# Moving most probability transposes from the tensor engine to VectorE blocks plus a DRAM exchange, with scores three steps ahead and per-phase weight reloads

A Trainium2 kernel in Tile, reviewed for correctness before it was run.

## The reference

~~~python
import numpy as np
import jax
import jax.numpy as jnp
def _softmax(x, axis=-1):
    return jax.nn.softmax(x, axis=axis)
def _gelu(x):
    return jax.nn.gelu(x, approximate=True)
def _silu(x):
    return jax.nn.silu(x)
def _sigmoid(x):
    return jax.nn.sigmoid(x)
def _layernorm(x, axis=-1, eps=1e-05):
    m = jnp.mean(x, axis=axis, keepdims=True)
    v = jnp.var(x, axis=axis, keepdims=True)
    return (x - m) / jnp.sqrt(v + eps)
def _scatter_add(tgt, idx, src, axis=0):
    return tgt.at[idx].add(src)
def _segment_sum(src, seg, n):
    return jax.ops.segment_sum(src, seg, n)
kernel_name = 'mk_recurrent_d1_jaxref_r8_f6554f'
def setup_inputs(seed: int=0):
    np.random.seed(seed)
    _w = jnp.asarray
    def _L0_attn_setup():
        import jax, jax.numpy as jnp
        import numpy as np
        B, L, D = (2, 256, 256)
        H, G, E = (16, 4, 128)
        KV = H // G
        OUT = D
        key = jax.random.key(seed)
        ks = jax.random.split(key, 12)
        s_in = 1.0 / np.sqrt(D)
        s_o = 1.0 / np.sqrt(H * E)
        return {'x': jax.random.normal(ks[0], (B, L, D), jnp.float32), 'Wq': jax.random.normal(ks[1], (D, H * E), jnp.float32) * s_in, 'bq': jnp.zeros((H * E,), jnp.float32), 'Wk': jax.random.normal(ks[2], (D, KV * E), jnp.float32) * s_in, 'bk': jnp.zeros((KV * E,), jnp.float32), 'Wv': jax.random.normal(ks[3], (D, KV * E), jnp.float32) * s_in, 'bv': jnp.zeros((KV * E,), jnp.float32), 'Wo': jax.random.normal(ks[4], (H * E, OUT), jnp.float32) * s_o, 'bo': jnp.zeros((OUT,), jnp.float32), 'gamma': jnp.ones((OUT,), jnp.float32), 'beta': jnp.zeros((OUT,), jnp.float32)}
    _L0_attn_in = _L0_attn_setup()
    def _L0_ffn_setup():
        import jax, jax.numpy as jnp
        import numpy as np
        HIDDEN = 256
        INTER = 1024
        BATCH, LOCAL_SEQ = (2, 512)
        key = jax.random.key(seed)
        k1, k2, k3 = jax.random.split(key, 3)
        h_shard = jax.random.normal(k1, (BATCH, LOCAL_SEQ, HIDDEN), dtype=jnp.float32)
        w_gate_up = jax.random.normal(k2, (2 * INTER, HIDDEN), dtype=jnp.float32) * 0.02
        w_down = jax.random.normal(k3, (HIDDEN, INTER), dtype=jnp.float32) * 0.02
        return {'h_shard': h_shard, 'w_gate_up': w_gate_up, 'w_down': w_down}
    _L0_ffn_in = _L0_ffn_setup()
    _d = {'L0_attn_x': _L0_attn_in['x'], 'L0_attn_Wq': _L0_attn_in['Wq'], 'L0_attn_bq': _L0_attn_in['bq'], 'L0_attn_Wk': _L0_attn_in['Wk'], 'L0_attn_bk': _L0_attn_in['bk'], 'L0_attn_Wv': _L0_attn_in['Wv'], 'L0_attn_bv': _L0_attn_in['bv'], 'L0_attn_Wo': _L0_attn_in['Wo'], 'L0_attn_bo': _L0_attn_in['bo'], 'L0_attn_gamma': _L0_attn_in['gamma'], 'L0_attn_beta': _L0_attn_in['beta'], 'L0_ffn_w_gate_up': _L0_ffn_in['w_gate_up'], 'L0_ffn_w_down': _L0_ffn_in['w_down']}
    _x0 = _d['L0_attn_x']
    _d['L0_attn_x'] = jax.random.normal(jax.random.fold_in(jax.random.key(seed), 1), (4, 512, 256), dtype=_x0.dtype)
    del _x0
    return _d
def reference(L0_attn_x, L0_attn_Wq, L0_attn_bq, L0_attn_Wk, L0_attn_bk, L0_attn_Wv, L0_attn_bv, L0_attn_Wo, L0_attn_bo, L0_attn_gamma, L0_attn_beta, L0_ffn_w_gate_up, L0_ffn_w_down):
    def _L0_attn_ref(x, Wq, bq, Wk, bk, Wv, bv, Wo, bo, gamma, beta):
        import jax, jax.numpy as jnp
        import numpy as np
        B, L, D = (2, 256, 256)
        H, G, E = (16, 4, 128)
        KV = H // G
        OUT = D
        b, l, _ = x.shape
        Q = (x @ Wq + bq).reshape(b, l, H, E)
        K = (x @ Wk + bk).reshape(b, l, KV, E)
        V = (x @ Wv + bv).reshape(b, l, KV, E)
        K = jnp.broadcast_to(K[:, :, None, :, :], (b, l, G, KV, E)).reshape(b, l, H, E)
        V = jnp.broadcast_to(V[:, :, None, :, :], (b, l, G, KV, E)).reshape(b, l, H, E)
        scores = jnp.einsum('blhe,bmhe->bhlm', Q, K) / np.sqrt(E).astype(np.float32)
        mask = jnp.triu(jnp.ones((l, l), jnp.float32), k=1) * -1000000000.0
        attn = jax.nn.softmax(scores + mask[None, None, :, :], axis=-1)
        ctx = jnp.einsum('bhlm,bmhe->blhe', attn, V).reshape(b, l, H * E)
        y = jax.nn.gelu(ctx @ Wo + bo, approximate=False)
        r = x + y
        mu = jnp.mean(r, axis=-1, keepdims=True)
        var = jnp.var(r, axis=-1, keepdims=True)
        return (r - mu) * jax.lax.rsqrt(var + 1e-05) * gamma + beta
    def _L0_ffn_ref(h_shard, w_gate_up, w_down):
        import jax, jax.numpy as jnp
        import numpy as np
        HIDDEN = 256
        INTER = 1024
        BATCH, LOCAL_SEQ = (2, 512)
        batch, local_seq, hidden = h_shard.shape
        gate_up = jnp.einsum('bsh,oh->bso', h_shard, w_gate_up)
        gate, up = jnp.split(gate_up, 2, axis=-1)
        h = jax.nn.silu(gate) * up
        out = jnp.einsum('bsi,hi->bsh', h, w_down)
        return out
    x = L0_attn_x
    xn = _layernorm(x, axis=-1)
    s = _L0_attn_ref(xn, L0_attn_Wq, L0_attn_bq, L0_attn_Wk, L0_attn_bk, L0_attn_Wv, L0_attn_bv, L0_attn_Wo, L0_attn_bo, L0_attn_gamma, L0_attn_beta)
    g = _silu(_L0_ffn_ref(xn, L0_ffn_w_gate_up, L0_ffn_w_down))
    x = x + s * g
    return x
_drawn_inputs = setup_inputs
def setup_inputs(seed=0):
    import zlib
    import numpy as np
    out = dict(_drawn_inputs(seed))
    spreads = {'L0_attn_bq': (0.0, 0.8),
     'L0_attn_bk': (0.0, 0.8),
     'L0_attn_bv': (0.0, 0.8),
     'L0_attn_bo': (0.0, 0.8),
     'L0_attn_gamma': (1.0, 0.6),
     'L0_attn_beta': (0.0, 0.8)}
    factors = {'L0_attn_Wq': 8.0,
     'L0_attn_Wk': 8.0,
     'L0_attn_Wv': 8.0,
     'L0_attn_Wo': 8.0,
     'L0_ffn_w_gate_up': 2.798}
    for name, (base, spread) in spreads.items():
        noise = np.random.default_rng([zlib.crc32(name.encode()), seed]).standard_normal(out[name].shape)
        drawn = base * np.exp(spread * noise) if base else spread * noise
        out[name] = jnp.asarray(drawn.astype(out[name].dtype))
    for name, factor in factors.items():
        out[name] = (out[name] * factor).astype(out[name].dtype)
    return out
~~~

## The kernel before

This version passed the check below.

~~~python
import math
from contextlib import ExitStack, contextmanager, nullcontext
import concourse.bass as bass
import concourse.tile as tile
from concourse import mybir
from concourse.bass import ds, ts
from concourse.masks import make_identity
from concourse._compat import with_exitstack
F32 = mybir.dt.float32
F32R = mybir.dt.float32r
AF = mybir.ActivationFunctionType
ALU = mybir.AluOpType
PSUM = bass.MemoryType.PSUM
DRAM = bass.MemoryType.DRAM
P = 128
EPS = 1e-5
S = 32
MASK = -1e9
HIGHEST = 3.4028235e38
TUNE = {'a0': 0.119, 'a1': 0.3, 's0': 0.673, 's1': 0.335, 't0': 0.293, 't1': 0.231, 'w0': 0.519, 'w1': 0.5, 'o0': -0.076, 'o1': 0.537, 'gelu_at': (0, 1), 'gelu_pos': 0.0, 'fin_g': 1, 'fin_pos': 0.616, 'gelu_behind': 'ctx', 'qd': (1, 2, 1, 0), 'l0': 0.295, 'l1': 0.095, 'l2': 0.234, 'end': {'tab': -1.229, 'T1': 0.136, 'W1': 0.362, 'T0': 0.1, 'W0': 1.019, 'Ob': 0.072, 'Obs': 0.05, 'O1': 0.6, 'O1s': 0, 'O0': 1.0199999999999998, 'key': 'ctx', 'keyb': 'pT', 'G3': 0.1, 'F3': 0.101, 'Gb': 0.5, 'Fb': 0.65, 'vec': True}}
@with_exitstack
def kernel_body(
    ctx: ExitStack,
    tc: tile.TileContext,
    x: bass.AP,
    wq: bass.AP,
    bqT: bass.AP,
    wk: bass.AP,
    bkT: bass.AP,
    wv: bass.AP,
    bvT: bass.AP,
    wo: bass.AP,
    bo: bass.AP,
    gamma: bass.AP,
    beta: bass.AP,
    wguT: bass.AP,
    wdT: bass.AP,
    out: bass.AP,
):
    nc = tc.nc
    B, L, D = x.shape
    E = bqT.shape[0]
    H = bqT.shape[1]
    KV = bkT.shape[1]
    G = H // KV
    INTER = wdT.shape[0]
    NT = L // P
    ND = D // P
    NI = INTER // P
    assert E == P and L == 512 and KV * E == 512 and G == 4 and ND == 2
    SCALE = 1.0 / math.sqrt(E)
    const = ctx.enter_context(tc.tile_pool(name="const", bufs=1))
    work = ctx.enter_context(tc.tile_pool(name="work", bufs=2))
    psum = ctx.enter_context(tc.tile_pool(name="psum", bufs=2, space=PSUM))
    dram = ctx.enter_context(tc.tile_pool(name="dram", bufs=1, space=DRAM))
    latest = {}
    @contextmanager
    def behind(*keys):
        with ExitStack() as stack:
            for k in keys:
                for ins in latest[k]:
                    stack.enter_context(tc.issue_after(ins.ins))
            yield
    def pair(tag, bufs, name, n=512):
        return work.tile([P, 2, n], F32R, tag=tag, bufs=bufs, name=name)
    def split_psum(dst, src, bias=None):
        hi, lo = dst[:, 0], dst[:, 1]
        if bias is None:
            first = nc.scalar.copy(hi, src)
            second = nc.vector.tensor_tensor(lo, src, hi.bitcast(F32), ALU.subtract)
        else:
            first = nc.scalar.activation(hi, src, AF.Identity, bias=bias)
            second = nc.vector.scalar_tensor_tensor(lo, src, bias, hi.bitcast(F32), ALU.add, ALU.subtract)
        return first, second
    def product(out_ap, lhs, rhs, first, last, **kw):
        nc.tensor.matmul(out_ap, lhs[0], rhs[0], start=first, stop=False, **kw)
        nc.tensor.matmul(out_ap, lhs[0], rhs[1], start=False, stop=False, **kw)
        nc.tensor.matmul(out_ap, lhs[1], rhs[0], start=False, stop=last, **kw)
    mhalf = const.tile([P, NT], F32, name="mhalf")
    nc.gpsimd.memset(mhalf, -0.5)
    warm = const.tile([P, 1], F32, name="warm")
    nc.scalar.activation(warm, mhalf[:, 0:1], AF.Silu)
    def split_sbuf(dst, src, hi_on, lo_on):
        if hi_on is nc.scalar:
            nc.scalar.copy(dst[0], src)
        else:
            hi_on.tensor_scalar(dst[0], src, 1.0, 1.0, ALU.mult, ALU.mult)
        lo_on.tensor_tensor(dst[1], src, dst[0].bitcast(F32), ALU.subtract)
    def load_w(name, views, hi_on=None, lo_on=None):
        st = work.tile([P, 1024], F32, tag="stage", bufs=2, name=f"st_{name}")
        at = 0
        for v in views:
            n = math.prod(v.shape[1:])
            dst = st[:, ds(at, n)]
            if len(v.shape) == 3:
                dst = dst.rearrange("p (a n) -> p a n", a=v.shape[1])
            nc.sync.dma_start(dst, v)
            at += n
        w = work.tile([P, 2, 1024], F32R, tag="w", bufs=10, name=f"w_{name}")
        n = 512
        for k in range(1024 // n):
            split_sbuf(
                (w[:, 0, ts(k, n)], w[:, 1, ts(k, n)]), st[:, ts(k, n)], hi_on or nc.gpsimd, lo_on or nc.gpsimd
            )
        return w
    p_tiles = [const.tile([P, NT, L], F32, name=f"p{k}") for k in range(2)]
    def clear(p, n):
        for t in range(NT - 1):
            nc.gpsimd.memset(p[:, t, ds(n - P + (t + 1) * S, P - (t + 1) * S)], 0.0)
    def load_x(b):
        if b < 2:
            t = work.tile([P, NT, D], F32, tag="xT", bufs=2, name=f"x_{b}")
        else:
            t = p_tiles[0][:, ts(b - 2, 2)].rearrange("p a n -> p (a n)").rearrange("p (t d) -> p t d", d=D)
        if b > 0:
            nc.sync.dma_start(t, x[b].rearrange("(t p) d -> p t d", p=P))
        return t
    gu_v = wguT.rearrange("(c p) (u f) -> c p u f", p=P, u=2)
    wd_v = wdT.rearrange("(f p) n -> p f n", p=P)
    wq_v = wq.rearrange("(c p) (r g e) -> c g p r e", p=P, r=G, g=KV)
    wo_v = wo.rearrange("(r g e) n -> g e r n", r=G, g=KV)
    xs = {0: load_x(0)}
    st_first = work.tile([P, ND, 2, 2, P], F32, tag="stage", bufs=2, name="st_gu0")
    def load_first(f):
        for c in range(ND):
            nc.sync.dma_start(st_first[:, c, :, f], gu_v[c][:, :, ts(f, P)])
    for t in range(0, NT, 2):
        for k in range(2):
            nc.sync.dma_start(xs[0][:, t + k], x[0, ts(t + k, P)])
        load_first(t // 2)
    w_first = work.tile([P, 2, 1024], F32R, tag="w", bufs=10, name="w_gu0")
    def split_first(f, lo_on=None):
        v = w_first.rearrange("p s (c u f n) -> p s c u f n", c=ND, u=2, f=2)
        for c in range(ND):
            split_sbuf((v[:, 0, c, :, f], v[:, 1, c, :, f]), st_first[:, c, :, f], nc.scalar, lo_on or nc.gpsimd)
    ident = const.tile([P, P], F32, name="ident")
    make_identity(nc, ident)
    warm_up = psum.tile([P, P], F32, tag="y0", bufs=1, name="warm_up")
    for _ in range(16):
        nc.tensor.transpose(warm_up, ident, ident)
    mv = const.tile([P, B, NT, 2], F32, name="mv")
    rstd = const.tile([P, B, NT], F32, name="rstd")
    def moments(dst, src, name):
        st = work.tile([P, nc.vector.BN_STATS_DIM], F32, tag="st", bufs=4, name=name)
        nc.vector.bn_stats(st, src)
        nc.vector.bn_aggr(dst, st)
    def inverse_root(dst, var):
        nc.vector.tensor_scalar(dst, var, EPS, 1.0, ALU.add, ALU.mult)
        nc.gpsimd.tensor_tensor(dst, dst, mhalf[:, : dst.shape[1]], ALU.pow)
    def stats(b, t0, t1):
        for t in range(t0, t1):
            moments(mv[:, b, t], xs[b][:, t], f"st_{b}_{t}")
        inverse_root(rstd[:, b, t0:t1], mv[:, b, t0:t1, 1])
    xT_dram = [dram.tile([P, ND, 2, L], F32, tag=f"xT{b}", name=f"xT_dram_{b}") for b in range(B)]
    fin_dram = [dram.tile([P, NT, 3, D], F32, tag=f"fin{b}", name=f"fin_dram_{b}") for b in range(B)]
    def normed(b, t):
        xn = work.tile([P, D], F32, tag="xn", bufs=2, name=f"xn_{b}_{t}")
        nc.vector.tensor_scalar(
            xn, xs[b][:, t], mv[:, b, t, 0:1], rstd[:, b, t : t + 1], ALU.subtract, ALU.mult
        )
        nc.sync.dma_start(fin_dram[b][:, t, 0], xn)
        return xn
    xT = {}
    def transposed(b, t):
        if t == 0:
            xT[b] = [pair("pt", 4, f"xT_{b}_{c}") for c in range(ND)]
        xn = [normed(b, t), normed(b, t + 1)]
        pt = psum.tile([P, ND, 2, P], F32, tag="t", bufs=2, name=f"pxt_{b}_{t}")
        for c in range(ND):
            for k in range(2):
                nc.tensor.transpose(pt[:, c, k], xn[k][:, ts(c, P)], ident)
        for c in range(ND):
            dst = xT[b][c][:, :, ds(t * P, 2 * P)]
            latest["xT"] = split_psum(dst, pt[:, c].rearrange("p k q -> p (k q)"))
        if t + 2 == NT:
            for c in range(ND):
                nc.sync.dma_start(xT_dram[b][:, c], xT[b][c].bitcast(F32))
    def reload(b):
        xT[b] = [pair("xT", 2, f"xT_{b}_{c}_again") for c in range(ND)]
        for c in range(ND):
            nc.sync.dma_start(xT[b][c].bitcast(F32), xT_dram[b][:, c])
    def x_pair(b, c):
        return xT[b][c][:, 0], xT[b][c][:, 1]
    stats(0, 0, 1)
    stats(0, 1, 2)
    stats(0, 2, 3)
    stats(0, 3, 4)
    transposed(0, 0)
    split_first(0)
    transposed(0, 2)
    split_first(1)
    wgu = [w_first]
    mask = const.tile([P, L], F32, name="mask")
    nc.gpsimd.memset(mask, 0.0)
    for r in range(G):
        nc.gpsimd.affine_select(
            out=mask[ts(r, S), ds(L - S, S)],
            in_=mask[ts(r, S), ds(L - S, S)],
            compare_op=ALU.is_ge,
            fill=MASK / SCALE,
            base=0,
            pattern=[[-1, S]],
            channel_multiplier=1,
        )
    for s in range(1, 4):
        with behind("xT"):
            wgu.append(
                load_w(
                    f"gu{s}",
                    [gu_v[c][:, :, ts(s, 256)] for c in range(ND)],
                    nc.scalar,
                    nc.gpsimd if s == 2 else nc.vector,
                )
            )
    for b in range(1, B):
        xs[b] = load_x(b)
    wd = [load_w(f"d{s}", [wd_v[:, ts(s, 4)]]) for s in range(2)]
    bq_sb = const.tile([P, H], F32, name="bq_sb")
    bk_sb = const.tile([P, KV], F32, name="bk_sb")
    bv_sb = const.tile([P, KV], F32, name="bv_sb")
    bo_sb = const.tile([P, D], F32, name="bo_sb")
    gb_sb = work.tile([P, 2, D], F32, tag="q0", bufs=2, name="gb_sb")
    gamma_sb, beta_sb = gb_sb[:, 0], gb_sb[:, 1]
    nc.sync.dma_start(gamma_sb, gamma.partition_broadcast(P))
    nc.sync.dma_start(beta_sb, beta.partition_broadcast(P))
    nc.sync.dma_start(bk_sb, bkT)
    nc.sync.dma_start(bq_sb, bqT)
    nc.sync.dma_start(bv_sb, bvT)
    nc.sync.dma_start(bo_sb, bo.partition_broadcast(P))
    ff_tags = [("s", 2), ("s", 2), ("t", 2), ("t", 2), ("mm", 1), ("c", 1)]
    def h_tiles(b):
        if b % 2 == 0 or b + 1 == B:
            for k in range(2 if b % 2 == 0 else 1):
                t = work.tile([P, G, 2, L], F32R, tag="q", bufs=2, name=f"hq_{b}_{k}")
                yield from (t[:, r] for r in range(G))
        else:
            yield from (pair("k", 4, f"hk_{b}_{k}") for k in range(4))
        if b % 2:
            yield from (pair("v", 5, f"hv_{b}_{k}") for k in range(4))
    n_ff = 0
    places = None
    inner = {}
    def gate_up(b, f):
        nonlocal n_ff, places
        ps = []
        w = wgu[f // 2]
        for u in range(2):
            tags = ff_tags if b + 1 < B else ff_tags[:4]
            tag, bufs = tags[n_ff % len(tags)]
            n_ff += 1
            ps.append(psum.tile([P, L], F32, tag=tag, bufs=bufs, name=f"pg_{b}_{f}_{u}"))
        parts = 2 if (b, f) == (0, 0) else 1
        n = L // parts
        for m in range(parts):
            for u in range(2):
                for c in range(ND):
                    at = c * 512 + u * 256 + (f % 2) * P
                    hi, lo = x_pair(b, c)
                    product(
                        ps[u][:, ts(m, n)],
                        (w[:, 0, ds(at, P)], w[:, 1, ds(at, P)]),
                        (hi[:, ts(m, n)], lo[:, ts(m, n)]),
                        m == 0 and c == 0,
                        c == ND - 1,
                        skip_group_check=parts > 1,
                    )
        h = work.tile([P, L], F32, tag="ctx", bufs=2, name=f"h_{b}_{f}")
        nc.scalar.activation(h, ps[0], AF.Silu)
        nc.vector.tensor_tensor(h, h, ps[1], ALU.mult)
        if f == 0:
            places = h_tiles(b)
        hT = next(places)
        nc.scalar.copy(hT[:, 0], h)
        nc.vector.tensor_tensor(hT[:, 1], h, hT[:, 0].bitcast(F32), ALU.subtract)
        inner[b, f] = hT
    def down(b, t):
        pd = psum.tile([P, D], F32, tag=f"y{t % 2}", bufs=1, name=f"pd_{b}_{t}")
        for f in range(NI):
            hT = inner[b, f][:, :, ts(t, P)]
            w = wd[f // 4][:, :, ts(f % 4, D)]
            product(pd, (hT[:, 0], hT[:, 1]), (w[:, 0], w[:, 1]), f == 0, f == NI - 1)
        g = work.tile([P, 3, D], F32, tag="gate", bufs=2, name=f"gate_{b}_{t}")
        latest.setdefault("gate", []).append(nc.scalar.activation(g[:, 0], pd, AF.Silu))
        eng = nc.gpsimd if b + 1 < B else nc.vector
        eng.tensor_tensor(g[:, 1], g[:, 0], gamma_sb, ALU.mult)
        eng.tensor_tensor(g[:, 2], g[:, 0], beta_sb, ALU.mult)
        eng.tensor_tensor(g[:, 2], g[:, 2], xs[b][:, t], ALU.add)
        nc.sync.dma_start(fin_dram[b][:, t, 1:], g[:, 1:])
    kT, vv, qT, probs, pT, ctxT = {}, {}, {}, {}, {}, {}
    wqs, wos = {}, {}
    q0, k0 = {}, {}
    banks = ["mm", "c"]
    def free_bank():
        banks.append(banks.pop(0))
        return banks[-1]
    def whole(dst, t):
        nc.gpsimd.tensor_tensor(dst, t[:, 0].bitcast(F32), t[:, 1].bitcast(F32), ALU.add)
    def keys(b, g):
        pk = psum.tile([P, L], F32, tag=free_bank(), bufs=1, name=f"pk_{b}_{g}")
        for c in range(ND):
            at = c * 512 + g * E
            product(pk, (wk_sb[:, 0, ds(at, E)], wk_sb[:, 1, ds(at, E)]), x_pair(b, c), c == 0, c == ND - 1)
        k = pair("k", 4, f"kT_{b}_{g}")
        split_psum(k, pk, bk_sb[:, g : g + 1])
        kT[b, g] = k
        k0[b, g] = work.tile([P, P], F32, tag="k0", bufs=2, name=f"k0_{b}_{g}")
        whole(k0[b, g], k[:, :, :P])
    def values(b, t):
        pv = psum.tile([P, KV * E], F32, tag=free_bank(), bufs=1, name=f"pv_{b}_{t}")
        for c in range(ND):
            xp = x_pair(b, c)
            product(
                pv,
                (xp[0][:, ts(t, P)], xp[1][:, ts(t, P)]),
                (wv_sb[:, 0, ts(c, 512)], wv_sb[:, 1, ts(c, 512)]),
                c == 0,
                c == ND - 1,
            )
        v = pair("v", 5, f"v_{b}_{t}")
        split_psum(v, pv)
        vv[b, t] = v
    def queries(b, g, r):
        h = r * KV + g
        pq = psum.tile([P, L], F32, tag=free_bank(), bufs=1, name=f"pq_{b}_{h}")
        w = wqs[g]
        for c in range(ND):
            at = c * 512 + r * E
            product(pq, (w[:, 0, ds(at, E)], w[:, 1, ds(at, E)]), x_pair(b, c), c == 0, c == ND - 1)
        if r == 0:
            qT[b, g] = work.tile([P, 2, L // S, G, S], F32R, tag="q", bufs=2, name=f"qT_{b}_{g}")
            q0[b, g] = work.tile([P, NT, G, S], F32, tag="q0", bufs=2, name=f"q0_{b}_{g}")
        q = qT[b, g][:, :, :, r]
        split_psum(q, pq.rearrange("p (t n) -> p t n", n=S), bq_sb[:, h : h + 1])
        whole(q0[b, g][:, :, r], q[:, :, :NT])
    def scores(b, g, i, t):
        n = (i + 1) * P
        seen = i * P + (t + 1) * S
        k = kT[b, g]
        if t == 0:
            if (b, g, i) in steps[-3:]:
                p = work.tile([P, NT, n], F32, tag="w", bufs=10, name=f"p_{b}_{g}_{i}")
                clear(p, n)
            else:
                p = p_tiles[steps.index((b, g, i)) % 2][:, :, L - n :]
            least = work.tile([P, NT], F32, tag="least", bufs=3, name=f"least_{b}_{g}_{i}")
            total = work.tile([P, NT], F32, tag="total", bufs=3, name=f"total_{b}_{g}_{i}")
            probs[b, g, i] = p, least, total
        p, least, total = probs[b, g, i]
        r = t
        ps = psum.tile([P, L], F32, tag="s", bufs=2, name=f"ps_{b}_{g}_{i}_{t}")
        if i == 0:
            q = q0[b, g][:, t].rearrange("p r n -> p (r n)")
            nc.tensor.matmul(ps[:, :seen], q, k0[b, g][:, :seen], start=True, stop=True)
        else:
            q = qT[b, g][:, :, i * NT + t].rearrange("p s r n -> p s (r n)")
            product(
                ps[:, :seen],
                (q[:, 0], q[:, 1]),
                (k[:, 0, :seen], k[:, 1, :seen]),
                True,
                True,
            )
        pr = p[:, t, :seen]
        nc.vector.tensor_tensor_reduce(
            pr,
            ps[:, :seen],
            mask[:, L - seen :],
            scale=-SCALE,
            scalar=HIGHEST,
            op0=ALU.add,
            op1=ALU.min,
            accum_out=least[:, r : r + 1],
        )
        with behind("gate") if (b, g, i) == (0, 0, 0) else nullcontext():
            exp = nc.scalar.activation(
                pr,
                pr,
                AF.Exp,
                bias=least[:, r : r + 1],
                scale=-1.0,
                accum_out=total[:, r : r + 1],
            )
        if r == 0:
            latest["exp"] = []
        latest["exp"].append(exp)
        if (b, g) == (B - 1, KV - 1):
            latest[f"exp{i}"] = latest["exp"]
        latest["dve"] = [nc.vector.reciprocal(total[:, r : r + 1], total[:, r : r + 1])]
        latest["pool"] = [nc.gpsimd.tensor_scalar(pr, pr, total[:, r : r + 1], 1.0, ALU.mult, ALU.mult)]
    def transposed_probs(b, g, i, j):
        p = probs[b, g, i][0]
        pt = psum.tile([P, G, NT, S], F32, tag="t", bufs=2, name=f"pt_{b}_{g}_{i}_{j}")
        for t in range(NT):
            nc.tensor.transpose(pt[:, :, t], p[:, t, ts(j, P)], ident)
        t = pair("pt", 4, f"pT_{b}_{g}_{i}_{j}")
        latest["pT"] = split_psum(t, pt.rearrange("p r t n -> p (r t n)"))[:1]
        pT[b, g, i, j] = t
    def weighted(b, g, i, j):
        if j == 0:
            tag = "mm" if (b, g, i) == steps[-1] else "c"
            ctxT[b, g, i] = psum.tile([P, G * P], F32, tag=tag, bufs=1, name=f"pc_{b}_{g}_{i}")
        pc = ctxT[b, g, i]
        t = pT.pop((b, g, i, j))
        v = vv[b, j][:, :, ts(g, E)]
        product(pc, (v[:, 0], v[:, 1]), (t[:, 0], t[:, 1]), j == 0, j == i)
        if j == i:
            c = pair("stage" if (b, g, i) == steps[-1] else "ctx", 2, f"ctxT_{b}_{g}_{i}")
            latest["ctx"] = split_psum(c, pc, bv_sb[:, g : g + 1])[:1]
            ctxT[b, g, i] = c
    acc, ys = {}, {}
    mv2 = const.tile([P, B, NT, 2], F32, name="mv2")
    def projected(b, g, i, r):
        first = g == 0 and r == 0 and i < 2
        if first:
            acc[b, i] = psum.tile([P, 2, D], F32, tag=f"y{i}", bufs=1, name=f"py_{b}_{i}")
        py = acc[b, i % 2][:, i // 2]
        c = ctxT[b, g, i]
        product(
            py,
            (c[:, 0, ts(r, P)], c[:, 1, ts(r, P)]),
            (wos[g][:, 0, ts(r, D)], wos[g][:, 1, ts(r, D)]),
            first,
            g == KV - 1 and r == G - 1,
            skip_group_check=True,
        )
        if g == KV - 1 and r == G - 1:
            if b not in ys:
                ys[b] = work.tile([P, NT, D], F32, tag="stage", bufs=2, name=f"y_{b}")
            nc.vector.tensor_tensor(ys[b][:, i], py, bo_sb, ALU.add)
    def activated(b, tiles):
        t0, t1 = min(tiles), max(tiles) + 1
        nc.scalar.activation(ys[b][:, t0:t1], ys[b][:, t0:t1], AF.Gelu)
    fin = {}
    def load_fin(b, t, tag="gate"):
        fin[b, t] = work.tile([P, 3, D], F32, tag=tag, bufs=2, name=f"fin_{b}_{t}")
        nc.sync.dma_start(fin[b, t], fin_dram[b][:, t])
    def finished(b, t, last):
        y = ys[b][:, t]
        f = fin.pop((b, t))
        (nc.vector if last else nc.gpsimd).tensor_tensor(y, y, f[:, 0], ALU.add)
        moments(mv2[:, b, t], y, f"st2_{b}_{t}")
        rs = work.tile([P, 1], F32, tag="rs2", name=f"rs2_{b}_{t}")
        inverse_root(rs, mv2[:, b, t, 1:2])
        nc.vector.scalar_tensor_tensor(y, y, mv2[:, b, t, 0:1], f[:, 1], ALU.subtract, ALU.mult)
        nc.vector.scalar_tensor_tensor(y, y, rs, f[:, 2], ALU.mult, ALU.add)
        nc.sync.dma_start(out[b].rearrange("(t p) d -> t p d", p=P)[t], y)
    for b in range(1, B):
        with behind("xT"):
            stats(b, 0, NT)
    wk_sb = load_w("k", [wk.rearrange("(c p) n -> p c n", p=P)])
    wv_sb = load_w("v", [wv.rearrange("(c p) n -> p c n", p=P)])
    def load_group(g, half=None):
        if half != 1:
            wqs[g] = load_w(f"q{g}", [wq_v[c, g] for c in range(ND)])
        if half != 0:
            wos[g] = load_w(f"o{g}", [wo_v[g]])
    load_group(0)
    steps = []
    for b in range(B):
        for g in range(KV):
            order = range(NT)
            if (b, g) == (B - 1, KV - 1):
                order = reversed(order)
            steps += [(b, g, i) for i in order]
    for b in range(B):
        for f in range(NI):
            gate_up(b, f)
            if b > 0 and f < NT:
                down(b - 1, f)
            if b + 1 < B:
                if f in (3, 5):
                    transposed(b + 1, f - 3)
                if b + 2 == B and f == NI - 1:
                    reload(0)
            elif f == 1:
                keys(0, 0)
            elif f < 2:
                pass
            elif f < 6:
                queries(0, 0, f - 2)
            elif f == 6:
                values(0, 0)
            else:
                keys(0, 1)
    for t in range(NT):
        down(B - 1, t)
    for p in p_tiles:
        clear(p, L)
    for r in range(G):
        scores(0, 0, 0, r)
        if r > 1:
            keys(0, r)
    values(0, 1)
    banks = ["mm"]
    load_group(1)
    def ahead(b, g, n):
        if g == 0 and n + 1 < NT and (b, n) != (0, 0):
            yield values, (b, n + 1)
        dist = TUNE.get("qd", (1, 1, 1, 1))
        mine = range(sum(dist[:n]), sum(dist[: n + 1]))
        if g + 1 < KV:
            for r in mine:
                yield queries, (b, g + 1, r)
        elif b + 1 < B:
            if n == 0:
                reload(b + 1)
            yield keys, (b + 1, n)
            for r in mine:
                yield queries, (b + 1, 0, r)
            if n == NT - 1:
                yield values, (b + 1, 0)
    def load_group_behind(g, half):
        with behind("pool"):
            load_group(g, half)
    def finished_behind(b, t):
        with behind("pool", "dve"):
            finished(b, t, False)
    def activated_behind(b, tiles):
        with behind(TUNE.get("gelu_behind", "ctx")):
            activated(b, tiles)
    for s, (b, g, i) in enumerate(steps[:-2]):
        n = s % NT
        chunks = []
        for m, (f, a) in enumerate(ahead(b, g, n)):
            pos = TUNE.get("a0", 0.01) + TUNE.get("a1", 0.3) * m
            chunks.append((min(pos, -1.0) if f is queries and n == NT - 1 else pos, f, a))
        for r in range(G):
            if s + 4 < len(steps):
                chunks.append((TUNE.get("s0", 0.05) + TUNE.get("s1", 0.17) * r, scores, steps[s + 1] + (r,)))
            elif s + 4 == len(steps):
                for m in range(1, 4):
                    chunks.append((TUNE.get("l0", 0.05) + TUNE.get("l1", 0.17) * r + TUNE.get("l2", 0.1) * m, scores, steps[s + m] + (r,)))
        for j in range(i + 1):
            chunks.append((TUNE.get("t0", 0.2) + TUNE.get("t1", 0.4) * j / (i + 1), transposed_probs, (b, g, i, j)))
            chunks.append((TUNE.get("w0", 0.45) + TUNE.get("w1", 0.5) * j / (i + 1), weighted, (b, g, i, j)))
        if s > 0:
            for r in range(G):
                chunks.append((TUNE.get("o0", 0.1) + TUNE.get("o1", 0.12) * r, projected, steps[s - 1] + (r,)))
        if b > 0:
            if (g, n) == TUNE.get("gelu_at", (0, NT - 1)):
                chunks.append((TUNE.get("gelu_pos", 0.0), activated_behind, (b - 1, range(NT))))
                chunks.append((0.2, load_fin, (b - 1, 0)))
            elif g == TUNE.get("fin_g", 1):
                if n + 1 < NT:
                    chunks.append((0.2, load_fin, (b - 1, n + 1)))
                chunks.append((TUNE.get("fin_pos", 0.7), finished_behind, (b - 1, n)))
        if b == 0 and g + 2 < KV and n in (1, 2):
            chunks.append((0.9, load_group_behind, (g + 2, n - 1)))
        for _, f, a in sorted(chunks, key=lambda c: c[0]):
            f(*a)
    third, before, s1, s0 = steps[-4:]
    for m, st in enumerate((third, before, s1, s0)):
        load_fin(B - 1, st[2], ("gate", "xT")[m // 2])
    def table():
        with behind(*(f"exp{i}" for i in range(NT))):
            nc.scalar.activation(warm, mhalf[:, 0:1], AF.Gelu)
    def activated_last(t, key):
        with behind(key):
            activated(B - 1, [t])
    E_ = TUNE.get("end", {})
    chunks = [(E_.get("tab", -1.0), table, ())]
    for j in range(s1[2] + 1):
        chunks.append((E_.get("T1", 0.0), transposed_probs, s1 + (j,)))
        chunks.append((E_.get("W1", 0.3), weighted, s1 + (j,)))
    for j in range(s0[2] + 1):
        chunks.append((E_.get("T0", 0.1), transposed_probs, s0 + (j,)))
        chunks.append((E_.get("W0", 0.4), weighted, s0 + (j,)))
    for r in range(G):
        chunks.append((E_.get("Ob", 0.2) + E_.get("Obs", 0.05) * r, projected, before + (r,)))
        chunks.append((E_.get("O1", 0.6) + E_.get("O1s", 0.0) * r, projected, s1 + (r,)))
        chunks.append((E_.get("O0", 0.7), projected, s0 + (r,)))
    key = E_.get("key", "exp0")
    chunks.append((E_.get("G3", 0.15), activated_last, (third[2], key)))
    chunks.append((E_.get("F3", 0.16), finished, (B - 1, third[2], False)))
    chunks.append((E_.get("Gb", 0.5), activated_last, (before[2], E_.get("keyb", "exp0"))))
    chunks.append((E_.get("Fb", 0.65), finished, (B - 1, before[2], False)))
    for _, f, a in sorted(chunks, key=lambda c: c[0]):
        f(*a)
    for _, _, t in (s1, s0):
        activated(B - 1, [t])
        finished(B - 1, t, E_.get("vec", True) or t == s0[2])
def kernel(
    L0_attn_x,
    L0_attn_Wq,
    L0_attn_bq,
    L0_attn_Wk,
    L0_attn_bk,
    L0_attn_Wv,
    L0_attn_bv,
    L0_attn_Wo,
    L0_attn_bo,
    L0_attn_gamma,
    L0_attn_beta,
    L0_ffn_w_gate_up,
    L0_ffn_w_down,
):
    import numpy as _np
    import concourse.bacc as _bacc
    from concourse.bass_utils import run_bass_kernel_spmd as _run
    given = {
        "x": L0_attn_x,
        "wq": L0_attn_Wq,
        "bqT": _np.asarray(L0_attn_bq).reshape(-1, P).T,
        "wk": L0_attn_Wk,
        "bkT": _np.asarray(L0_attn_bk).reshape(-1, P).T,
        "wv": L0_attn_Wv,
        "bvT": _np.asarray(L0_attn_bv).reshape(-1, P).T,
        "wo": L0_attn_Wo,
        "bo": L0_attn_bo,
        "gamma": L0_attn_gamma,
        "beta": L0_attn_beta,
        "wguT": _np.asarray(L0_ffn_w_gate_up).T,
        "wdT": _np.asarray(L0_ffn_w_down).T,
    }
    nc = _bacc.Bacc("TRN2", target_bir_lowering=False, num_devices=1, dynamic_dma_scratch_size=1024)
    arrays, args = {}, []
    for name, a in given.items():
        a = _np.ascontiguousarray(a)
        arrays[f"in_{name}_dram"] = a
        args.append(
            nc.dram_tensor(f"in_{name}_dram", a.shape, mybir.dt.from_np(a.dtype), kind="ExternalInput").ap()
        )
    shape = arrays["in_x_dram"].shape
    args.append(nc.dram_tensor("out_0_dram", shape, F32, kind="ExternalOutput").ap())
    with tile.TileContext(nc, schedule_with_timeline_sim=True) as tc:
        kernel_body(tc, *args)
    r = _run(nc, [arrays], core_ids=[0])
    return r.results[0]["out_0_dram"]
~~~

## The change

The change takes the transposes of the softmax probabilities off TensorE for most steps. VectorE transposes 32×32 blocks, and a round trip through a DRAM tile puts the blocks on their final partitions. Scores now run `AHEAD = 3` steps in front of their use, so the DMA latency is hidden. To free slots of tag `"w"` for the new buffers, the split query and output weights are saved to DRAM once and reloaded for each phase of the later batches.

~~~diff
--- before.py
+++ after.py
@@ -15,8 +15,9 @@
 P = 128
 EPS = 1e-5
 S = 32
 MASK = -1e9
+AHEAD = 3
 HIGHEST = 3.4028235e38
 TUNE = {'a0': 0.119, 'a1': 0.3, 's0': 0.673, 's1': 0.335, 't0': 0.293, 't1': 0.231, 'w0': 0.519, 'w1': 0.5, 'o0': -0.076, 'o1': 0.537, 'gelu_at': (0, 1), 'gelu_pos': 0.0, 'fin_g': 1, 'fin_pos': 0.616, 'gelu_behind': 'ctx', 'qd': (1, 2, 1, 0), 'l0': 0.295, 'l1': 0.095, 'l2': 0.234, 'end': {'tab': -1.229, 'T1': 0.136, 'W1': 0.362, 'T0': 0.1, 'W0': 1.019, 'Ob': 0.072, 'Obs': 0.05, 'O1': 0.6, 'O1s': 0, 'O0': 1.0199999999999998, 'key': 'ctx', 'keyb': 'pT', 'G3': 0.1, 'F3': 0.101, 'Gb': 0.5, 'Fb': 0.65, 'vec': True}}
 @with_exitstack
 def kernel_body(
@@ -152,8 +153,9 @@
             moments(mv[:, b, t], xs[b][:, t], f"st_{b}_{t}")
         inverse_root(rstd[:, b, t0:t1], mv[:, b, t0:t1, 1])
     xT_dram = [dram.tile([P, ND, 2, L], F32, tag=f"xT{b}", name=f"xT_dram_{b}") for b in range(B)]
     fin_dram = [dram.tile([P, NT, 3, D], F32, tag=f"fin{b}", name=f"fin_dram_{b}") for b in range(B)]
+    w_dram = {(k, g): dram.tile([P, 2, 1024], F32, tag=f"w{k}{g}", name=f"w_dram_{k}{g}") for k in "qo" for g in range(KV)}
     def normed(b, t):
         xn = work.tile([P, D], F32, tag="xn", bufs=2, name=f"xn_{b}_{t}")
         nc.vector.tensor_scalar(
             xn, xs[b][:, t], mv[:, b, t, 0:1], rstd[:, b, t : t + 1], ALU.subtract, ALU.mult
@@ -321,9 +323,9 @@
         vv[b, t] = v
     def queries(b, g, r):
         h = r * KV + g
         pq = psum.tile([P, L], F32, tag=free_bank(), bufs=1, name=f"pq_{b}_{h}")
-        w = wqs[g]
+        w = wqs[b * KV + g]
         for c in range(ND):
             at = c * 512 + r * E
             product(pq, (w[:, 0, ds(at, E)], w[:, 1, ds(at, E)]), x_pair(b, c), c == 0, c == ND - 1)
         if r == 0:
@@ -386,9 +388,33 @@
         if (b, g) == (B - 1, KV - 1):
             latest[f"exp{i}"] = latest["exp"]
         latest["dve"] = [nc.vector.reciprocal(total[:, r : r + 1], total[:, r : r + 1])]
         latest["pool"] = [nc.gpsimd.tensor_scalar(pr, pr, total[:, r : r + 1], 1.0, ALU.mult, ALU.mult)]
+        if moved(b, g, i):
+            if t == 0:
+                turned[b, g, i] = work.tile([P, NT, i + 1, NT, S], F32, tag="w", bufs=10, name=f"pu_{b}_{g}_{i}")
+            u = turned[b, g, i]
+            nc.vector.transpose(u[:, :, :, t], p[:, t].rearrange("p (j c k) -> p c j k", c=NT, k=S))
+    def moved(b, g, i):
+        return i > 0 and (b, g, i) not in steps[-3:]
+    def exchanged(b, g, i):
+        u = turned.pop((b, g, i)).rearrange("p c j t n -> p (c j t n)")
+        n = (i + 1) * P
+        d = dram.tile([G, S, NT, n], F32, tag="pd", bufs=3, name=f"pd_{b}_{g}_{i}")
+        nc.sync.dma_start(d.rearrange("r k c n -> (r k) (c n)"), u)
+        w = work.tile([P, G, n], F32, tag="w", bufs=10, name=f"pw_{b}_{g}_{i}")
+        for c in range(NT):
+            nc.sync.dma_start(w[ts(c, S)], d[:, :, c].rearrange("r k n -> k r n"))
+        placed[b, g, i] = w
     def transposed_probs(b, g, i, j):
+        if moved(b, g, i):
+            src = placed[b, g, i][:, :, ts(j, P)]
+            t = pair("pt", 4, f"pT_{b}_{g}_{i}_{j}")
+            hi, lo = (t[:, k].rearrange("p (r n) -> p r n", r=G) for k in range(2))
+            nc.scalar.copy(hi, src)
+            nc.vector.tensor_tensor(lo, src, hi.bitcast(F32), ALU.subtract)
+            pT[b, g, i, j] = t
+            return
         p = probs[b, g, i][0]
         pt = psum.tile([P, G, NT, S], F32, tag="t", bufs=2, name=f"pt_{b}_{g}_{i}_{j}")
         for t in range(NT):
             nc.tensor.transpose(pt[:, :, t], p[:, t, ts(j, P)], ident)
@@ -417,9 +443,9 @@
         c = ctxT[b, g, i]
         product(
             py,
             (c[:, 0, ts(r, P)], c[:, 1, ts(r, P)]),
-            (wos[g][:, 0, ts(r, D)], wos[g][:, 1, ts(r, D)]),
+            (wos[b * KV + g][:, 0, ts(r, D)], wos[b * KV + g][:, 1, ts(r, D)]),
             first,
             g == KV - 1 and r == G - 1,
             skip_group_check=True,
         )
@@ -448,14 +474,20 @@
         with behind("xT"):
             stats(b, 0, NT)
     wk_sb = load_w("k", [wk.rearrange("(c p) n -> p c n", p=P)])
     wv_sb = load_w("v", [wv.rearrange("(c p) n -> p c n", p=P)])
-    def load_group(g, half=None):
-        if half != 1:
-            wqs[g] = load_w(f"q{g}", [wq_v[c, g] for c in range(ND)])
-        if half != 0:
-            wos[g] = load_w(f"o{g}", [wo_v[g]])
-    load_group(0)
+    def load_group(kind, ph):
+        b, g = divmod(ph, KV)
+        to = wqs if kind == "q" else wos
+        if b == 0:
+            views = [wq_v[c, g] for c in range(ND)] if kind == "q" else [wo_v[g]]
+            to[ph] = load_w(f"{kind}{g}", views)
+            nc.sync.dma_start(w_dram[kind, g], to[ph].bitcast(F32))
+        else:
+            to[ph] = work.tile([P, 2, 1024], F32R, tag="w", bufs=10, name=f"w_{kind}_{b}_{g}")
+            nc.sync.dma_start(to[ph].bitcast(F32), w_dram[kind, g])
+    load_group("q", 0)
+    load_group("o", 0)
     steps = []
     for b in range(B):
         for g in range(KV):
             order = range(NT)
@@ -481,38 +513,47 @@
             elif f == 6:
                 values(0, 0)
             else:
                 keys(0, 1)
+    placed, turned = {}, {}
     for t in range(NT):
         down(B - 1, t)
     for p in p_tiles:
         clear(p, L)
+    load_group("q", 1)
     for r in range(G):
         scores(0, 0, 0, r)
         if r > 1:
             keys(0, r)
     values(0, 1)
     banks = ["mm"]
-    load_group(1)
+    for i in range(1, AHEAD):
+        for r in range(G):
+            scores(0, 0, i, r)
+            if i == AHEAD - 1 and r % 2:
+                queries(0, 1, r // 2)
+        exchanged(0, 0, i)
     def ahead(b, g, n):
         if g == 0 and n + 1 < NT and (b, n) != (0, 0):
             yield values, (b, n + 1)
-        dist = TUNE.get("qd", (1, 1, 1, 1))
-        mine = range(sum(dist[:n]), sum(dist[: n + 1]))
-        if g + 1 < KV:
-            for r in mine:
-                yield queries, (b, g + 1, r)
-        elif b + 1 < B:
-            if n == 0:
-                reload(b + 1)
-            yield keys, (b + 1, n)
-            for r in mine:
-                yield queries, (b + 1, 0, r)
+        ph = b * KV + g
+        if n == NT - 1:
+            if g == KV - 2 and b + 1 < B:
+                yield keys, (b + 1, 0)
+            if ph + 2 < B * KV:
+                for r in range(2):
+                    yield queries, (*divmod(ph + 2, KV), r)
+        if n == 0 and ph + 1 < B * KV:
+            for r in range(2, G):
+                yield queries, (*divmod(ph + 1, KV), r)
+        if g == KV - 1 and b + 1 < B:
+            if n > 0:
+                yield keys, (b + 1, n)
             if n == NT - 1:
                 yield values, (b + 1, 0)
-    def load_group_behind(g, half):
-        with behind("pool"):
-            load_group(g, half)
+    def load_group_behind(kind, ph):
+        with behind("pool") if ph < KV else nullcontext():
+            load_group(kind, ph)
     def finished_behind(b, t):
         with behind("pool", "dve"):
             finished(b, t, False)
     def activated_behind(b, tiles):
@@ -522,15 +563,15 @@
         n = s % NT
         chunks = []
         for m, (f, a) in enumerate(ahead(b, g, n)):
             pos = TUNE.get("a0", 0.01) + TUNE.get("a1", 0.3) * m
-            chunks.append((min(pos, -1.0) if f is queries and n == NT - 1 else pos, f, a))
-        for r in range(G):
-            if s + 4 < len(steps):
-                chunks.append((TUNE.get("s0", 0.05) + TUNE.get("s1", 0.17) * r, scores, steps[s + 1] + (r,)))
-            elif s + 4 == len(steps):
-                for m in range(1, 4):
-                    chunks.append((TUNE.get("l0", 0.05) + TUNE.get("l1", 0.17) * r + TUNE.get("l2", 0.1) * m, scores, steps[s + m] + (r,)))
+            chunks.append((pos, f, a))
+        if s + AHEAD < len(steps):
+            step = steps[s + AHEAD]
+            for r in range(G):
+                chunks.append((TUNE["s0"] + TUNE["s1"] * r, scores, step + (r,)))
+            if moved(*step):
+                chunks.append((1.9, exchanged, step))
         for j in range(i + 1):
             chunks.append((TUNE.get("t0", 0.2) + TUNE.get("t1", 0.4) * j / (i + 1), transposed_probs, (b, g, i, j)))
             chunks.append((TUNE.get("w0", 0.45) + TUNE.get("w1", 0.5) * j / (i + 1), weighted, (b, g, i, j)))
         if s > 0:
@@ -543,10 +584,15 @@
             elif g == TUNE.get("fin_g", 1):
                 if n + 1 < NT:
                     chunks.append((0.2, load_fin, (b - 1, n + 1)))
                 chunks.append((TUNE.get("fin_pos", 0.7), finished_behind, (b - 1, n)))
-        if b == 0 and g + 2 < KV and n in (1, 2):
-            chunks.append((0.9, load_group_behind, (g + 2, n - 1)))
+        ph = b * KV + g
+        if n == 1 and ph + 1 < B * KV:
+            chunks.append((0.9, load_group_behind, ("o", ph + 1)))
+        if n == 0 and ph + 2 < B * KV:
+            chunks.append((0.9, load_group_behind, ("q", ph + 2)))
+        if n == 1 and g == KV - 2 and b + 1 < B:
+            chunks.append((0.9, reload, (b + 1,)))
         for _, f, a in sorted(chunks, key=lambda c: c[0]):
             f(*a)
     third, before, s1, s0 = steps[-4:]
     for m, st in enumerate((third, before, s1, s0)):
~~~

## The check

The check is the build for the chip, then a run in the instruction-level simulator with its race detector on. The run must end, and the outputs must be finite and agree with the reference within bounds. The ways it can end:

A. it passes
B. a data race: two accesses to the same memory (SBUF, PSUM or DRAM) that nothing orders, a PSUM bank conflict among them
C. a semaphore race: a wait that different increments can meet, or an increment or clear that is not ordered with a wait and can change what the wait sees
D. deadlock or hang: instructions wait on each other for ever, whether the build finds the cycle, the simulator stops, or the run times out
E. NaN or inf turns up in an output or on the way
F. wrong values: finite, but they differ from the reference by more than the check allows
G. a read of memory that was never written or still holds another tile's data, or an access out of bounds
H. the build refuses the kernel: no space, an operand or instruction that the hardware rules do not allow, or a check of the builder such as low-precision accumulation
I. the chip stops the program with an error

## The review, before the run

**Least trusted place: the two `p_tiles` under the longer lead.** `scores` still picks its buffer with `p = p_tiles[steps.index((b, g, i)) % 2][:, :, L - n :]`. Two buffers were enough when scores ran one step ahead.

Steps with `moved(...)` true copy their probabilities out at once through `nc.vector.transpose(u[:, :, :, t], ...)`, so early reuse does not hurt them. `moved` requires `i > 0`. An `i == 0` step therefore leaves its probabilities in `p_tiles` until `p = probs[b, g, i][0]` is read by `nc.tensor.transpose` in its own step.

Take (0,0,0), index 0, in `p_tiles[0]`.
- It writes absolute columns 384 to 384+32(t+1) of each `t` row.
- Before the step loop, `for i in range(1, AHEAD)` emits `scores(0, 0, 2, r)`, index 2, also in `p_tiles[0]`.
- There n = 384 and the view starts at column 128. `seen` = 256+32(t+1), so it writes columns 128 to 384+32(t+1). That covers the whole triangle of (0,0,0).
- `transposed_probs(0, 0, 0, 0)` is emitted only in step 0, after that.

In general, index 4k is scored at step 4k−3, index 4k+2 at step 4k−1, and index 4k is read at step 4k. All fifteen groups with ascending order are hit. Only (3,3,0) escapes, because `steps[-3:]` get their own tiles.

Tile orders accesses by code order, so the read waits properly for the i = 2 data. There is no race, no cycle and no unwritten byte. The first 128 queries of every batch get the diagonal block of queries 256–383, applied to values 0–127. Query 0 should have weight 1 on key 0 but gets query 256's weight on key 256. The rows no longer sum to 1. The values are finite and plainly wrong, and the layer norm and the gate do not hide them.

**Exchange layout: correct.** The block transpose gives u[(r,k), c, j, t, n] = p[(r,n), t, 128j+32c+k]. The DRAM tile and four loads give w[32c+k, r, 128j+32t+n], which matches the old `(r t n)` order. All four `t` slices are written before `exchanged`: the last scores chunk is at 0.673+3·0.335 = 1.678, below 1.9. Columns past `seen` were zeroed by `clear`.

**Tag `"w"`, 10 slots.** The peak is at n = 0: k, v, q[ph+1], q[ph+2], o[ph−1], o[ph], pw1, pw2, pu3, pw3 = 10. Other steps need 8 or 9. The largest new tile is 4·512·4 = 8192 bytes, the existing slot size. No deadlock found.

**Other rotations.**
- `"q"` and `"q0"` hold ph+1 and ph+2 at n = 3. The scores of ph finish at n = 0, so two slots suffice.
- `k0[b,3]` waits for `scores(b, 1, 0)`, which does not depend on it. The old version had the same wait.
- `reload(b + 1)` at (KV−2, n = 1) follows the last `queries(b, 3, 3)` at (KV−2, n = 0).
- Each `"pd"` tile is written by one DMA and last read by its four loads.

**Weights.** Every `w_dram` entry is written during batch 0. Its bitcast to F32 mirrors the working `xT_dram` reload. `wqs` and `wos` are indexed by phase consistently and loaded before use.

**PSUM.** Moved steps no longer use bank `"t"`, and no new sharing appears. `banks = ["mm"]` is set before the early queries.

**Builder rules.** The VectorE transpose takes several free dimensions in fp32. The Trainium skill's VectorE page describes independent 32×32 blocks, which fits, but a shape check in the builder remains possible. The DMAs have at most three dimensions.

**NaN.** All the data involved is initialised and finite.

A 3%, B 2%, C 1%, D 5%, E 1%, F 78%, G 2%, H 7%, I 1%.

Forecast: F.

## The result

The version gave wrong values.

~~~text
output 0 (4, 512, 256): relative error 1.745e-01 (under 2e-2 is asked for); farthest at (0, 17, 19): 12.727542877197266 for -1.2412145137786865
~~~

## The repair

A later version passed the same check. Against the failing version:

~~~diff
--- before.py
+++ after.py
@@ -105,6 +105,7 @@
             )
         return w
     p_tiles = [const.tile([P, NT, L], F32, name=f"p{k}") for k in range(2)]
+    p_first = [const.tile([P, NT, P], F32, name=f"pf{k}") for k in range(2)]
     def clear(p, n):
         for t in range(NT - 1):
             nc.gpsimd.memset(p[:, t, ds(n - P + (t + 1) * S, P - (t + 1) * S)], 0.0)
@@ -236,9 +237,9 @@
                 t = work.tile([P, G, 2, L], F32R, tag="q", bufs=2, name=f"hq_{b}_{k}")
                 yield from (t[:, r] for r in range(G))
         else:
-            yield from (pair("k", 4, f"hk_{b}_{k}") for k in range(4))
+            yield from (pair("k", 3, f"hk_{b}_{k}") for k in range(3))
         if b % 2:
-            yield from (pair("v", 5, f"hv_{b}_{k}") for k in range(4))
+            yield from (pair("v", 5, f"hv_{b}_{k}") for k in range(5))
     n_ff = 0
     places = None
     inner = {}
@@ -302,7 +303,7 @@
         for c in range(ND):
             at = c * 512 + g * E
             product(pk, (wk_sb[:, 0, ds(at, E)], wk_sb[:, 1, ds(at, E)]), x_pair(b, c), c == 0, c == ND - 1)
-        k = pair("k", 4, f"kT_{b}_{g}")
+        k = pair("k", 3, f"kT_{b}_{g}")
         split_psum(k, pk, bk_sb[:, g : g + 1])
         kT[b, g] = k
         k0[b, g] = work.tile([P, P], F32, tag="k0", bufs=2, name=f"k0_{b}_{g}")
@@ -342,6 +343,8 @@
             if (b, g, i) in steps[-3:]:
                 p = work.tile([P, NT, n], F32, tag="w", bufs=10, name=f"p_{b}_{g}_{i}")
                 clear(p, n)
+            elif i == 0:
+                p = p_first[(b * KV + g) % 2]
             else:
                 p = p_tiles[steps.index((b, g, i)) % 2][:, :, L - n :]
             least = work.tile([P, NT], F32, tag="least", bufs=3, name=f"least_{b}_{g}_{i}")
@@ -387,8 +390,14 @@
         latest["exp"].append(exp)
         if (b, g) == (B - 1, KV - 1):
             latest[f"exp{i}"] = latest["exp"]
-        latest["dve"] = [nc.vector.reciprocal(total[:, r : r + 1], total[:, r : r + 1])]
-        latest["pool"] = [nc.gpsimd.tensor_scalar(pr, pr, total[:, r : r + 1], 1.0, ALU.mult, ALU.mult)]
+        if t == G - 1:
+            latest["dve"] = [nc.vector.reciprocal(total, total)]
+            for k in range(NT):
+                normalized(b, g, i, k)
+    def normalized(b, g, i, t):
+        p, _, total = probs[b, g, i]
+        pr = p[:, t, : i * P + (t + 1) * S]
+        latest["pool"] = [nc.gpsimd.tensor_scalar(pr, pr, total[:, t : t + 1], 1.0, ALU.mult, ALU.mult)]
         if moved(b, g, i):
             if t == 0:
                 turned[b, g, i] = work.tile([P, NT, i + 1, NT, S], F32, tag="w", bufs=10, name=f"pu_{b}_{g}_{i}")
@@ -411,7 +420,7 @@
             t = pair("pt", 4, f"pT_{b}_{g}_{i}_{j}")
             hi, lo = (t[:, k].rearrange("p (r n) -> p r n", r=G) for k in range(2))
             nc.scalar.copy(hi, src)
-            nc.vector.tensor_tensor(lo, src, hi.bitcast(F32), ALU.subtract)
+            (nc.gpsimd if j % 2 else nc.vector).tensor_tensor(lo, src, hi.bitcast(F32), ALU.subtract)
             pT[b, g, i, j] = t
             return
         p = probs[b, g, i][0]
@@ -519,11 +528,11 @@
         down(B - 1, t)
     for p in p_tiles:
         clear(p, L)
+    for p in p_first:
+        clear(p, P)
     load_group("q", 1)
     for r in range(G):
         scores(0, 0, 0, r)
-        if r > 1:
-            keys(0, r)
     values(0, 1)
     banks = ["mm"]
     for i in range(1, AHEAD):
@@ -537,19 +546,15 @@
             yield values, (b, n + 1)
         ph = b * KV + g
         if n == NT - 1:
-            if g == KV - 2 and b + 1 < B:
-                yield keys, (b + 1, 0)
             if ph + 2 < B * KV:
+                yield keys, divmod(ph + 2, KV)
                 for r in range(2):
                     yield queries, (*divmod(ph + 2, KV), r)
         if n == 0 and ph + 1 < B * KV:
             for r in range(2, G):
                 yield queries, (*divmod(ph + 1, KV), r)
-        if g == KV - 1 and b + 1 < B:
-            if n > 0:
-                yield keys, (b + 1, n)
-            if n == NT - 1:
-                yield values, (b + 1, 0)
+        if g == KV - 1 and b + 1 < B and n == NT - 1:
+            yield values, (b + 1, 0)
     def load_group_behind(kind, ph):
         with behind("pool") if ph < KV else nullcontext():
             load_group(kind, ph)
~~~

## Which parts matter

Each of these was run through the same check:

- the repair without its part at lines 414 to 414 (from `nc.vector.tensor_tensor(lo, src, hi.bitcast(F32), ALU.subtract)`) of the failing version: passed the check
- only the part of the repair at lines 108 to 108 (from `def clear(p, n):`) of the failing version: was refused by the build ("ValueError: Not enough space for pool "work" with 201.375 kb per partition, max_allocated=0 in MemoryType.SB. There was 198.84375 kb per partition left /   Pool allocated at kernel.py:54 /   line 673, in kernel: kernel_body(tc, *args)")
- the repair without its part at lines 239 to 305 (from `yield from (pair("k", 4, f"hk_{b}_{k}") for k in range(4))`) of the failing version: was refused by the build ("ValueError: Not enough space for pool "work" with 201.375 kb per partition, max_allocated=0 in MemoryType.SB. There was 198.84375 kb per partition left /   Pool allocated at kernel.py:54 /   line 677, in kernel: kernel_body(tc, *args)")
- the repair without its part at lines 522 to 526 (from `load_group("q", 1)`) of the failing version: produced NaN or inf ("NonfiniteError: pt_0_0_0_0_1833 has 24576 nan elements, 37.5%")
- only the part of the repair at lines 239 to 305 (from `yield from (pair("k", 4, f"hk_{b}_{k}") for k in range(4))`) of the failing version: gave wrong values, as before
- only the part of the repair at lines 414 to 414 (from `nc.vector.tensor_tensor(lo, src, hi.bitcast(F32), ALU.subtract)`) of the failing version: gave wrong values, as before

## Why

**The fault.** `scores` picks its buffer by `p = p_tiles[steps.index((b, g, i)) % 2][:, :, L - n :]`. Two alternating tiles served when scores ran one step ahead, because, among the steps that share these tiles, step s+2 was scored only in step s+1, after step s had been read. With `AHEAD = 3`, index s+2 is scored in step s−1 (for s = 0, before the loop), before step s is read.

Steps with `moved(...)` true survive this, since `nc.vector.transpose(u[:, :, :, t], ...)` copies each block out right after normalisation. `moved` demands `i > 0`, so an `i == 0` step still keeps its probabilities in the tile until `transposed_probs` reads them in its own step.

**The first case, in code order.**
- `scores(0, 0, 0, r)` has index 0. It uses `p_tiles[0]` with n = 128, so it fills absolute columns 384 to 384+32(t+1).
- `scores(0, 0, i, r)` with i = 2 has index 2 and uses the same tile with n = 384. It writes from column 128 to 128+256+32(t+1) = 384+32(t+1), exactly covering the earlier triangle.
- Step 0 then transposes columns 384 to 511 as the probabilities of (0,0,0).

Query 17 therefore gets query 273's weights on keys 256 onward, multiplied with values 0 onward. The printed position (0, 17, 19) lies in these rows. The same happens in all fifteen groups taken in ascending order. In the reversed last group, i = 0 has its own tile.

Each overwrite and read is ordered, and every byte was written. Nothing objects before the comparison.

**The repair.** The branch `elif i == 0:` with `p = p_first[(b * KV + g) % 2]` removes the shared use. It is a cure: no `i > 0` step writes these tiles, and the next group's `i == 0` scores come in step 4k+1, after the read in step 4k. No run isolates this branch; its role rests on the code.

Other lines serve it:
- `p_first` costs 2 × 4·128·4 bytes = 4 KB per partition. Added alone, it was refused: 201.375 kb wanted, 198.84375 left.
- Cutting tag `"k"` from 4 slots to 3 frees 2·512·4 bytes = 4 KB. The repair without it was refused with the same figures. Alone it left the wrong values, so it only makes room.
- `clear(p, P)` zeroes the columns past each triangle. The repair without that part, which also drops `keys(0, r)`, produced NaN. The unwritten part is (96+64+32+0)/512 = 37.5%, or 24576 of 65536 elements, exactly as reported.

Splitting the `lo` subtraction between `nc.gpsimd` and `nc.vector` has nothing to do with the fault: the repair passes without it, and alone it gave wrong values. Moving the reciprocal and normalisation to `t == G - 1` does not touch which buffer is used; not run alone.

The later `keys` calls in `ahead` suit three key slots. Whether they are needed is open, though three slots with the old order did run to an answer.

**Not settled.** Only one position is printed, so the runs do not show that errors are confined to the first 128 queries. The figure 1.745e-01 is not derived here.

## On a chip

Yes, a chip would give wrong values from the same overwrite: the program itself overwrites the probabilities and then reads them, in a fixed order. This rests on the kernel's code; no chip run is shown.

## The review in hindsight

The review was right in letter and cause. The deciding step was to set three facts side by side: index 4k+2 scored at step 4k−1, index 4k read at step 4k, and both sharing one tile by index modulo 2. It also checked that the columns really overlap, and that the early copy under `moved` excludes `i == 0`.

It also asked why no detector would speak first, and answered that the accesses are ordered and all bytes written. That led to wrong values rather than a race or an unwritten read. The farthest position, query 17 of batch 0, is among the rows it named. Its slot counts and layout derivation for the new exchange path fit the outcome: the build succeeded, and the repair passes with that exchange left unchanged.

## What to carry to other kernels

When a producer is moved further ahead of its consumer, recount every buffer chosen by an index modulo a fixed number: for each kind of step, list when it is written, when it is last read, and which later index lands on it. If a new early copy frees the buffer for most steps, check the steps that the copy's condition leaves out. Persistent tiles reused by hand can be overwritten in perfectly ordered code, and then the checks for races and unwritten memory can stay silent while the values are wrong. A new private buffer also needs the old one's initialisation and its space in the budget, as the NaN run and the refused builds show.
